# A change to a kernel

A Trainium2 kernel in Tile. Each change is traced through the code before it is run; then its result is given, and at the end why.

## The inputs

From the reference program:

~~~python
kernel_name = 'mk_gnn_resnorm_d1_gnn_128_8f17db'
def setup_inputs(seed: int = 0):
    np.random.seed(seed)
    _w = jnp.asarray
    def _rec_inputs():
        import jax
        import jax.numpy as jnp
        _gk = jax.random.key(seed)
        x = -0.0008691 + 1 * jax.random.normal(jax.random.fold_in(_gk, 1), (50000, 128), jnp.float32)
        _s = jax.random.randint(jax.random.fold_in(_gk, 2), (800000,), 0, 50000, jnp.int32)
        _d = jax.random.randint(jax.random.fold_in(_gk, 3), (800000,), 0, 50000, jnp.int32)
        _loop = jnp.arange(50000, dtype=jnp.int32)
        src = jnp.concatenate([_s, _d, _loop])
        dst = jnp.concatenate([_d, _s, _loop])
        _o = jnp.argsort(dst, stable=True)
        src = src[_o]
        dst = dst[_o]
        edge_type_2 = jax.random.randint(jax.random.fold_in(_gk, 12), (1650000,), 0, 2, jnp.int32)
        return x, src, dst, edge_type_2
    x, src, dst, edge_type_2 = _rec_inputs()
    def _L0_gnn_setup():
        import jax, jax.numpy as jnp
        import numpy as np
        IN_DIM = 128
        OUT_DIM = 128
        N_NODES = 10000
        N_EDGES = 640000
        key = jax.random.key(seed)
        ks = jax.random.split(key, 9)
        X = jax.random.normal(ks[0], (N_NODES, IN_DIM), dtype=jnp.float32)
        edge_index = jax.random.randint(ks[1], (2, N_EDGES), 0, N_NODES, dtype=jnp.int64)
        edge_types = jax.random.randint(ks[2], (N_EDGES,), 0, 2, dtype=jnp.int64)
        s = 1.0 / np.sqrt(IN_DIM)
        W_data = jax.random.uniform(ks[3], (OUT_DIM, IN_DIM), minval=-s, maxval=s, dtype=jnp.float32)
        b_data = jax.random.uniform(ks[4], (OUT_DIM,), minval=-s, maxval=s, dtype=jnp.float32)
        W_control = jax.random.uniform(ks[5], (OUT_DIM, IN_DIM), minval=-s, maxval=s, dtype=jnp.float32)
        b_control = jax.random.uniform(ks[6], (OUT_DIM,), minval=-s, maxval=s, dtype=jnp.float32)
        W_self = jax.random.uniform(ks[7], (OUT_DIM, IN_DIM), minval=-s, maxval=s, dtype=jnp.float32)
        b_self = jax.random.uniform(ks[8], (OUT_DIM,), minval=-s, maxval=s, dtype=jnp.float32)
        return {'X': X, 'edge_index': edge_index, 'edge_types': edge_types, 'W_data': W_data, 'b_data': b_data, 'W_control': W_control, 'b_control': b_control, 'W_self': W_self, 'b_self': b_self}
    _L0_gnn_all = _L0_gnn_setup()
    _L0_gnn_in = {k: v for k, v in _L0_gnn_all.items() if k in ('W_data', 'b_data', 'W_control', 'b_control', 'W_self', 'b_self', )}
    del _L0_gnn_all
    return {
        "x": x,
        "src": src,
        "dst": dst,
        "edge_type_2": edge_type_2,
        "L0_gnn_W_data": _L0_gnn_in["W_data"],
        "L0_gnn_b_data": _L0_gnn_in["b_data"],
        "L0_gnn_W_control": _L0_gnn_in["W_control"],
        "L0_gnn_b_control": _L0_gnn_in["b_control"],
        "L0_gnn_W_self": _L0_gnn_in["W_self"],
        "L0_gnn_b_self": _L0_gnn_in["b_self"],
    }
~~~

## The kernel

This version passes the check below.

~~~python
import numpy as np
from contextlib import ExitStack
from itertools import zip_longest
import concourse.bacc as bacc
import concourse.bass as bass
import concourse.tile as tile
from concourse import mybir
from concourse._compat import with_exitstack
from concourse.bass_utils import run_bass_kernel_spmd
from concourse.masks import make_identity
F32 = mybir.dt.float32
BF16 = mybir.dt.bfloat16
U8 = mybir.dt.uint8
I32 = mybir.dt.int32
AF = mybir.ActivationFunctionType
ALU = mybir.AluOpType
AX = mybir.AxisListType
SP = mybir.EngineType.SP
DVE = mybir.EngineType.DVE
ACT = mybir.EngineType.Activation
N = 50000
D = 128
ROW = 4 * D
E = 1650000
P = 128
EPS = 1e-5
CH = 128
DST_PAD = 65536
R = 12
W = 60
Q = 2
PASS = 6
B = 112
C = R * Q
F = 43
TURNS = (34, 35)
S = sum(TURNS)
LOADS = 3
BEGIN = (0, -(-Q * TURNS[0] // 4) * 4)
X = BEGIN[1] + -(-Q * TURNS[1] // 4) * 4
R1 = R + 1
C1 = Q * R1
SIZES = [P] * R
SIZE = sum(SIZES)
CE = Q * SIZE
BE = CE + Q * (F + S)
NBLK = 2 + (E - CE) // BE
REST = E - CE - (NBLK - 2) * BE
REST_ROWS = [min(n, max(0, REST - q * SIZE - sum(SIZES[:r]))) for q in range(Q) for r, n in enumerate(SIZES)]
RCH = sum(n > 0 for n in REST_ROWS)
assert len(SIZES) == R and sum(REST_ROWS) == REST
GB = 10
GROUPS = -(-NBLK // GB)
GC = GB * C1
AHEAD = 2
SLOTS = 10
RAHEAD = 5
LOOP = 2048.0
COLS = 256
U = 35
CPP = -(-(-(-E // CH) + U) // P)
NCH = CPP * P
EPAD = NCH * CH
BIG = 16384.0
NB = 125
BLOCKS = N // NB
G = 8
BGROUPS = BLOCKS // G
QB = -(-BLOCKS // P)
assert NB * BLOCKS == N and G * BGROUPS == BLOCKS and (QB * P) % G == 0 and NCH < BIG
TBL = GROUPS * GB
GS = GB * Q
SPAN = 4
WIDE = SPAN * B
WG = -(-NBLK // SPAN)
CLAMPED = "it was clamped to this"
def plain(b):
    return b == 0 or b >= NBLK - 1
def row_bcast(ap, n=P):
    return bass.AP(tensor=ap.tensor, offset=ap.offset, ap=[[0, n], *ap.ap])
def straight(ctx, tc, c, x, x_t, edges_t, edges_f, src_x, dst_first, first_p, out):
    nc = tc.nc
    keep = ctx.enter_context(tc.tile_pool(name="keep", bufs=1))
    keep_ps = ctx.enter_context(tc.tile_pool(name="keep_ps", bufs=1, space=bass.MemoryType.PSUM))
    dram = ctx.enter_context(tc.tile_pool(name="vdram", bufs=2, space=bass.MemoryType.DRAM))
    eds = ctx.enter_context(tc.tile_pool(name="eds", bufs=2))
    ohp = ctx.enter_context(tc.tile_pool(name="ohp", bufs=AHEAD + 1))
    gat = ctx.enter_context(tc.tile_pool(name="gat", bufs=SLOTS))
    fil = ctx.enter_context(tc.tile_pool(name="fil", bufs=2))
    stp = ctx.enter_context(tc.tile_pool(name="stp", bufs=3))
    ps = ctx.enter_context(tc.tile_pool(name="ps", bufs=4, space=bass.MemoryType.PSUM))
    ps_r = ctx.enter_context(tc.tile_pool(name="ps_r", bufs=1, space=bass.MemoryType.PSUM))
    ps_l = ctx.enter_context(tc.tile_pool(name="ps_l", bufs=1, space=bass.MemoryType.PSUM))
    ps_o = ctx.enter_context(tc.tile_pool(name="ps_o", bufs=1, space=bass.MemoryType.PSUM))
    ctx.enter_context(tc.manual_schedule())
    idx0 = keep.tile([P, C1], I32, name="idx0")
    nc.sync.dma_start(idx0, edges_t[:, :C1])
    num = keep.tile([P, 2 * W], F32, name="num")
    nc.gpsimd.iota(num, pattern=[[1, 2 * W]], base=0, channel_multiplier=0,
                   allow_small_or_imprecise_dtypes=True)
    FILL = Q * F + C1
    small = keep_ps.tile([P, 2 * W + F + 2 * FILL + 2], F32, name="small")
    num_ps, rank_no_ps = small[:, :2 * W], small[:, 2 * W:2 * W + F]
    lists = [small[:, 2 * W + F + i * FILL:][:, :FILL] for i in range(2)]
    sums_at = [small[:Q * F, 2 * W + F + 2 * FILL + i:][:, :1] for i in range(2)]
    ones_b = keep.tile([P, P], BF16, name="ones_b")
    nc.vector.memset(ones_b, 1.0)
    below = keep.tile([P, P], BF16, name="below")
    nc.gpsimd.affine_select(out=below, in_=ones_b, pattern=[[1, P]], compare_op=ALU.is_gt, fill=0.0,
                            base=0, channel_multiplier=-1)
    nc.vector.tensor_copy(num_ps, num)
    rank_no = keep.tile([P, F], F32, name="rank_no")
    nc.vector.tensor_scalar(rank_no, num[:, :F], -LOOP, None, op0=ALU.add)
    nc.vector.tensor_copy(rank_no_ps, rank_no)
    node_no = keep.tile([Q * F, 2 * P], F32, name="node_no")
    nc.gpsimd.iota(node_no, pattern=[[1, 2 * P]], base=0, channel_multiplier=0,
                   allow_small_or_imprecise_dtypes=True)
    to_row = keep.tile([P, 2, P], BF16, name="to_row")
    nc.vector.memset(to_row, 0.0)
    for t in range(2):
        nc.vector.memset(to_row[:, t, t:t + 1], 1.0)
    bias = keep.tile([3, D], F32, name="bias")
    for i, b in enumerate((c["b_data"], c["b_ctrl"], c["b_self"])):
        nc.scalar.dma_start(bias[i:i + 1, :], row_bcast(b, 1))
    loads = {}
    col_g, rk_g, stay_g, v_g, cb_g, vp_g, vd_g = {}, {}, {}, {}, {}, {}, {}
    stats = keep.tile([P, 2, 2, GROUPS], F32, name="stats")
    nc.vector.memset(stats, 0.0)
    loops = keep.tile([P, GROUPS], F32, name="loops")
    one_g = {}
    def load_edges(g):
        t = eds.tile([1, GB * X], I32, name="one_g")
        nc.sync.dma_start(t, src_x[None, g * GB * X:(g + 1) * GB * X])
        one_g[g] = t
        t = eds.tile([P, 3, GB, C1], I32, name="sdt", bufs=1)
        nc.sync.dma_start(t.rearrange("p m b c -> p (m b c)"), edges_t[:, g * 3 * GC:(g + 1) * 3 * GC])
        f = eds.tile([GS, 3, F], I32, name="sdt_f", bufs=1)
        nc.sync.dma_start(f.rearrange("s m f -> s (m f)"), edges_f[g * GS:(g + 1) * GS, :])
        loads[g] = {n: t[:, m] for m, n in enumerate("sdt")} | {n + "f": f[:, m] for m, n in enumerate("sdt")}
    load_edges(0)
    BL = TBL
    first_i = keep.tile([P, BL, Q], I32, name="first_i")
    nc.sync.dma_start(first_i.rearrange("p b q -> p (b q)"), row_bcast(dst_first))
    base = keep.tile([P, BL, 1], F32, name="base")
    nc.vector.tensor_scalar(base, first_i[:, :, 0:1], 0.0, float(N - B), op0=ALU.max, op1=ALU.min)
    nc.vector.memset(base[:, 0:1, :], 0.0)
    nc.vector.memset(base[:, NBLK - 1:, :], float(N - B))
    begin = keep.tile([P, BL, Q], F32, name="begin")
    nc.vector.tensor_tensor(begin, first_i, base.to_broadcast([P, BL, Q]), op=ALU.subtract)
    nc.vector.tensor_scalar(begin, begin, 0.0, float(B - W), op0=ALU.max, op1=ALU.min)
    two_p = keep.tile([GS, 2, GROUPS], I32, name="two_p")
    nc.sync.dma_start(two_p, first_p.rearrange("s (m g) -> s m g", m=2))
    base_p = keep.tile([GS, GROUPS], F32, name="base_p")
    nc.vector.tensor_scalar(base_p, two_p[:, 1, :], 0.0, float(N - B), op0=ALU.max, op1=ALU.min)
    begin_p = keep.tile([GS, GROUPS], F32, name="begin_p")
    nc.vector.tensor_tensor(begin_p, two_p[:, 0, :], base_p, op=ALU.subtract)
    nc.vector.tensor_scalar(begin_p, begin_p, 0.0, float(B - W), op0=ALU.max, op1=ALU.min)
    nc.vector.tensor_tensor(begin_p, begin_p, base_p, op=ALU.add)
    wide = keep.tile([1, WG, SPAN], F32, name="wide")
    bases_f = keep.tile([1, WG * SPAN], F32, name="bases_f")
    nc.vector.memset(bases_f, float(N - B))
    nc.vector.tensor_copy(bases_f[:, :NBLK], base[0:1, :NBLK, 0])
    first_of_span = bases_f.rearrange("o (w s) -> o w s", s=SPAN)
    nc.vector.tensor_scalar(wide, first_of_span[:, :, 0:1].to_broadcast([1, WG, SPAN]), float(N - WIDE), None, op0=ALU.min)
    within = keep.tile([1, WG, SPAN], F32, name="within")
    nc.vector.tensor_tensor(within, first_of_span, wide, op=ALU.subtract)
    at_i = keep.tile([1, WG * SPAN, 4], I32, name="at_i")
    nc.vector.tensor_copy(at_i[:, :NBLK, :Q], begin[0:1, :NBLK, :])
    nc.vector.tensor_scalar(at_i[:, :, 3], within.rearrange("o w s -> o (w s)"), 0.0, float(WIDE - B), op0=ALU.max, op1=ALU.min)
    nc.vector.tensor_tensor(begin, begin, base.to_broadcast([P, BL, Q]), op=ALU.add)
    base_i = keep.tile([1, WG, 2 * SPAN], I32, name="base_i")
    nc.vector.tensor_scalar(base_i[:, :, 0], wide[:, :, 0], 4.0, None, op0=ALU.mult)
    nc.vector.tensor_scalar(base_i[:, :, 1:1 + SPAN], first_of_span, float(ROW), None, op0=ALU.mult)
    shift = keep.tile([1, NBLK], F32, name="shift")
    nc.vector.memset(shift, 0.0)
    nc.vector.tensor_tensor(shift[:, 1:], base[0:1, 1:NBLK, 0], base[0:1, :NBLK - 1, 0], op=ALU.subtract)
    nc.vector.tensor_scalar(at_i[:, :NBLK, 2], shift, 0.0, float(B), op0=ALU.max, op1=ALU.min)
    RING = 3
    sums = [keep.tile([P, 3, 2 * B], F32, name=f"sums{i}") for i in range(RING)]
    def clear_sums():
        for t in sums:
            nc.vector.memset(t, 0.0)
            nc.vector.memset(t[0:3, 2, :], 1.0)
            nc.vector.memset(t[0:2, 2, :], 0.0)
    def columns_of(d, t, first, name):
        rel = eds.tile(list(d.shape), F32, name="rel" + name, bufs=1)
        for r, a, f in first(rel, d):
            nc.vector.tensor_tensor(r, a, f, op=ALU.subtract)
        col = eds.tile(list(d.shape), F32, name="col" + name, bufs=1 if name else 2)
        nc.vector.tensor_scalar(col, t, 0.0, float(W), op0=ALU.not_equal, op1=ALU.mult)
        nc.vector.tensor_tensor(col, col, rel, op=ALU.add)
        return col, rel
    def check(d, rel, at, name):
        chk = eds.tile(list(d.shape), F32, name="chk" + name, bufs=1)
        nc.vector.scalar_tensor_tensor(chk, d, float(DST_PAD), rel, op0=ALU.is_lt, op1=ALU.mult)
        axes = AX.XY if len(d.shape) == 3 else AX.X
        nc.vector.tensor_reduce(at[0], chk, axes, ALU.min)
        nc.vector.tensor_reduce(at[1], chk, axes, ALU.max)
    def packed(src, col, name):
        lim = eds.tile(list(col.shape), F32, name="lim" + name, bufs=1)
        nc.vector.tensor_scalar(lim, col, 0.0, float(COLS - 1), op0=ALU.max, op1=ALU.min)
        v = eds.tile(list(col.shape), F32, name="v" + name)
        nc.vector.scalar_tensor_tensor(v, src, float(COLS), lim, op0=ALU.mult, op1=ALU.add)
        return v
    def columns(g):
        a = loads.pop(g)
        first = begin[:, g * GB:(g + 1) * GB, :]
        steps = "p b (q r) -> p b q r"
        def first_of(rel, d):
            yield (rel.rearrange(steps, r=R1), d.rearrange(steps, r=R1),
                   first[:, :, :, None].to_broadcast([P, GB, Q, R1]))
        def first_of_f(rel, d):
            yield rel, d, begin_p[:, g:g + 1].to_broadcast([GS, F])
        h = eds.tile([P, GB, Q, R1], BF16, name="h_loop", bufs=1)
        nc.vector.memset(h, 0.0)
        nc.vector.tensor_tensor(h[:, :, :, :R], a["s"].rearrange(steps, r=R1)[:, :, :, :R],
                                a["d"].rearrange(steps, r=R1)[:, :, :, :R], op=ALU.is_equal)
        rank = ps_r.tile([P, GB * Q, R1], F32, name="rank")
        hs_ = h.rearrange("p b q r -> p (b q) r")
        nc.tensor.matmul(rank, below, hs_, start=True, stop=False)
        for r in range(R):
            nc.tensor.matmul(rank[:, :, r + 1:], ones_b, hs_[:, :, r:r + 1].to_broadcast([P, GB * Q, R - r]),
                             start=False, stop=r == R - 1)
        col, rel = columns_of(a["d"], a["t"], first_of, "")
        check(a["d"], rel, [stats[:, 0, m, g:g + 1] for m in range(2)], "")
        col_f, rel_f = columns_of(a["df"], a["tf"], first_of_f, "_f")
        check(a["df"], rel_f, [stats[:GS, 1, m, g:g + 1] for m in range(2)], "_f")
        v = packed(a["s"], col, "")
        v_f = packed(a["sf"], col_f, "_f")
        cb = eds.tile([P, GB, C1], F32, name="cb")
        nc.vector.tensor_scalar(cb, a["t"], 0.0, float(P), op0=ALU.not_equal, op1=ALU.mult)
        nc.vector.tensor_tensor(cb, cb, a["d"], op=ALU.add)
        nc.vector.tensor_tensor(cb, cb, base[:, g * GB:(g + 1) * GB, :].to_broadcast([P, GB, C1]), op=ALU.subtract)
        rk = eds.tile([P, GB, C1], F32, name="rk")
        nc.vector.scalar_tensor_tensor(rk.rearrange("p b c -> p (b c)"), h.rearrange("p b q r -> p (b q r)"), -LOOP,
                                       rank.rearrange("p s r -> p (s r)"), op0=ALU.mult, op1=ALU.add)
        at = Q if g == 0 else 0
        n = (min((g + 1) * GB, NBLK - 1) - g * GB) * Q
        if n > at:
            nc.vector.tensor_reduce(loops[:, g:g + 1], rank[:, at:n, R:], AX.XY, ALU.min)
        else:
            nc.vector.memset(loops[:, g:g + 1], float(F))
        stay = eds.tile([P, GB, C1], F32, name="stay")
        nc.vector.scalar_tensor_tensor(stay, rk, F - LOOP, v, op0=ALU.is_ge, op1=ALU.mult)
        col_g[g], rk_g[g], stay_g[g], cb_g[g], vp_g[g] = col, rk, stay, cb, v_f
        if g == GROUPS - 1:
            idxs[NBLK - 1] = a["s"][:, NBLK - 1 - g * GB, :]
    def spread_out(g):
        vd_g[g] = dram.tile([GS * F], F32, name="vd")
        nc.sync.dma_start(vd_g[g].rearrange("(s f) -> s f", f=F), vp_g.pop(g))
    def spread_in(g):
        v = eds.tile([P, GB, Q, F], F32, name="vf_all")
        nc.sync.dma_start(v.rearrange("p b q f -> p (b q f)"), row_bcast(vd_g.pop(g)))
        v_g[g] = v
    def fill(b):
        if plain(b):
            return
        g, i = divmod(b, GB)
        two = lists[b % 2]
        vf, cb = two[:, :Q * F], two[:, Q * F:]
        nc.vector.tensor_copy(vf, v_g[g][:, i].rearrange("p q f -> p (q f)"))
        nc.vector.tensor_copy(cb, cb_g[g][:, i, :])
        m = fil.tile([P, C1, F], F32, name="m", bufs=1)
        nc.vector.tensor_tensor(m, rk_g[g][:, i, :, None].to_broadcast([P, C1, F]),
                                rank_no_ps[:, None, :].to_broadcast([P, C1, F]), op=ALU.is_equal)
        new = fil.tile([P, C1, F], F32, name="new", bufs=1)
        nc.vector.tensor_tensor(new.rearrange("p (q r) f -> p q r f", r=R1), m.rearrange("p (q r) f -> p q r f", r=R1),
                                vf.rearrange("p (q f) -> p q f", f=F)[:, :, None, :].to_broadcast([P, Q, R1, F]),
                                op=ALU.mult)
        v = fil.tile([P, C1], F32, name="v_new")
        nc.vector.tensor_reduce(v, new, AX.X, ALU.add)
        vi = fil.tile([P, C1], I32, name="vi")
        nc.vector.tensor_tensor(vi, v, stay_g[g][:, i, :], op=ALU.add)
        idx = fil.tile([P, C1], I32, name="idx", bufs=RAHEAD + 2)
        nc.vector.tensor_single_scalar(idx, vi, COLS.bit_length() - 1, op=ALU.logical_shift_right)
        nc.vector.scalar_tensor_tensor(col_g[g][:, i, :], idx, -float(COLS), vi, op0=ALU.mult, op1=ALU.add)
        idxs[b] = idx
        old = fil.tile([P, C1, F], F32, name="old", bufs=1)
        nc.vector.tensor_tensor(old, m, cb[:, :, None].to_broadcast([P, C1, F]), op=ALU.mult)
        by = fil.tile([P, Q, F], BF16, name="by")
        with nc.allow_low_precision(reason="whole numbers below 256, one of them not 0"):
            nc.vector.tensor_reduce(by, old.rearrange("p (q r) f -> p q f r", r=R1), AX.X, ALU.add)
        bys[b] = by
    def left_out_columns(b):
        if not plain(b):
            pc = sums_at[b % 2]
            nc.tensor.matmul(pc, bys.pop(b).rearrange("p q f -> p (q f)"), ones_b[:, 0:1], start=True, stop=True)
            pcs[b] = pc
    def left_out_matrix(b):
        if not plain(b):
            z = fil.tile([Q * F, 2, P], BF16, name="z", bufs=RAHEAD + 1)
            at = fil.tile([Q * F, 1], F32, name="at")
            nc.vector.tensor_copy(at, pcs.pop(b))
            nc.vector.tensor_scalar(z.rearrange("p t n -> p (t n)"), node_no, at, None, op0=ALU.is_equal)
            zs[b] = z
    def left_out_numbers(b):
        if not plain(b):
            z = zs.pop(b)
            pl = ps_l.tile([P, 3, P], F32, name="pl")
            nc.tensor.matmul(pl[:, :2, :].rearrange("p t n -> p (t n)"), ones_b[:Q * F, :],
                             z.rearrange("p t n -> p (t n)"), start=True, stop=True)
            for t in range(2):
                nc.tensor.matmul(pl[:, 2, :], to_row[:Q * F, t, :], z[:, t, :], start=t == 0, stop=t == 1)
            pls[b] = pl
    def left_out_rows(b):
        if not plain(b):
            rows = pls[b][:, :2, :B]
            nc.vector.tensor_tensor(rows, rows, xTs[b][:, None, :].to_broadcast([P, 2, B]), op=ALU.mult)
    def chunks_of(b, q):
        n = RCH if b == NBLK - 1 else C if b < NBLK else 0
        return range(q * R, max(q * R, min((q + 1) * R, n)))
    def column(k):
        return k // R * R1 + k % R
    def steps_of(b):
        return [q for q in range(Q) if len(chunks_of(b, q))]
    def passes_of(b):
        for p in range(C // PASS):
            q = p * PASS // R
            yield q, [k for k in chunks_of(b, q) if k // PASS == p]
    idxs = {0: idx0}
    bys, pcs, zs, pls, bases, ats, ys = {}, {}, {}, {}, {}, {}, {}
    ohs, cnts, accs, xTs, pos, hs, mvs, sds, os_ = {}, {}, {}, {}, {}, {}, {}, {}, {}
    x_t_bytes = x_t.bitcast(U8)
    out_bytes = out.rearrange("n d -> (n d)").bitcast(U8)
    wides, places = {}, {}
    def window(b):
        if b % SPAN:
            return
        n = min(SPAN, NBLK - b)
        w = b // SPAN
        _, regs = nc.values_load_multi_w_load_instructions(
            base_i[0:1, w, :1 + n], engines=[SP], min_val=0, max_val=(N - B) * ROW,
            skip_runtime_bounds_check_because=CLAMPED)
        for i in range(n):
            bases[b + i] = regs[1 + i]
        at = nc.s_assert_within(regs[0], 0, (N - WIDE) * 4, skip_runtime_bounds_check_because=CLAMPED)
        xw = stp.tile([P, WIDE], F32, name="xw")
        nc.sync.dma_start(xw.bitcast(U8), x_t_bytes[:, bass.ds(at, 4 * WIDE)])
        wides[w] = xw
    def positions(b):
        _, regs = nc.values_load_multi_w_load_instructions(
            at_i[0:1, b, :], engines=[DVE], min_val=0, max_val=WIDE - B, skip_runtime_bounds_check_because=CLAMPED)
        tops = [B - W] * Q + [B, WIDE - B]
        places[b] = [nc.s_assert_within(r, 0, top, skip_runtime_bounds_check_because=CLAMPED)
                     for r, top in zip(regs, tops)]
        xT = stp.tile([P, B], F32, name="xT", bufs=5)
        nc.vector.tensor_copy(xT, wides[b // SPAN][:, bass.ds(places[b][3], B)])
        xTs[b] = xT
    def onehot(b):
        g, i = divmod(b, GB)
        oh = ohp.tile([P, C1, 2 * W], F32, name="oh")
        nc.vector.tensor_tensor(oh, col_g[g][:, i, :, None].to_broadcast([P, C1, 2 * W]),
                                num_ps[:, None, :].to_broadcast([P, C1, 2 * W]), op=ALU.is_equal)
        ohs[b] = oh
    def counts(b):
        cnt = ohp.tile([P, Q, 2 * W], BF16, name="cnt")
        with nc.allow_low_precision(reason="whole numbers up to R1"):
            nc.vector.tensor_reduce(cnt, ohs[b].rearrange("p (q r) w -> p q w r", r=R1), AX.X, ALU.add)
        cnts[b] = cnt
    ROW_SLOTS = AHEAD + 2
    RANGE = dict(min_val=0, max_val=(N - 1) * ROW, skip_runtime_bounds_check_because="where a node's row is")
    x_bytes = x.rearrange("n d -> (n d)").bitcast(U8)[None, :]
    fetched = [[tc.alloc_semaphore(f"fetched{j}_{i}") for i in range(ROW_SLOTS)] for j in range(2)]
    def offsets(b):
        if not plain(b):
            g, i = divmod(b, GB)
            ats[b] = stp.tile([1, X], I32, name="at_x", bufs=AHEAD + 2)
            nc.vector.tensor_scalar(ats[b], one_g[g][:, i * X:(i + 1) * X], float(ROW), None, op0=ALU.mult)
    def part_of(n, part):
        return -(-n * part // (4 * LOADS)) * 4 if part < LOADS else n
    def single_rows(b, part):
        if part == 0:
            ys[b] = stp.tile([S, Q, D], F32, name="yx", bufs=ROW_SLOTS)
        both = []
        for j, (eng, dma) in enumerate(((SP, nc.sync), (ACT, nc.scalar))):
            n = Q * TURNS[j]
            k0, k1 = part_of(n, part), part_of(n, part + 1)
            at = BEGIN[j]
            _, rows = nc.values_load_multi_w_load_instructions(ats[b][0:1, at + k0:at + k1], engines=[eng], **RANGE)
            both.append([(dma, fetched[j][b % ROW_SLOTS], *divmod(k0 + k, TURNS[j]), sum(TURNS[:j]), row)
                         for k, row in enumerate(rows)])
        for pair in zip_longest(*both):
            for dma, sem, q, k, at, row in filter(None, pair):
                copy = dma.dma_start(ys[b][at + k:at + k + 1, q, :].bitcast(U8), x_bytes[:, bass.ds(row, ROW)])
                copy.then_inc(sem, 16)
                tc.no_tile_sem_insts.add(copy.ins.name)
                tc.add_to_no_dep_group(f"single{b}", copy.ins)
    def rows_fetched(b):
        times = len(range(b % ROW_SLOTS or ROW_SLOTS, b + 1, ROW_SLOTS))
        for j in range(2):
            wait = nc.tensor.wait_ge(fetched[j][b % ROW_SLOTS], 16 * Q * TURNS[j] * times)
        tc.declare_fence(wait.ins, group=f"single{b}")
    landed = [tc.alloc_semaphore(f"landed{i}") for i in range(SLOTS)]
    seen = [0] * SLOTS
    pass_no = [0]
    x_rows = x.bitcast(U8)
    def gathers(b, ks):
        i = pass_no[0] % SLOTS
        pass_no[0] += 1
        y = gat.tile([P, PASS, D], F32, name="y")
        for k in ks:
            r = REST_ROWS[k] if b == NBLK - 1 else SIZES[k % R]
            copy = nc.gpsimd.indirect_dma_start(
                out=y[:r, k % PASS, :].bitcast(U8), out_offset=None, in_=x_rows,
                in_offset=bass.IndirectOffsetOnAxis(ap=idxs[b][:r, column(k):column(k) + 1], axis=0))
            copy.then_inc(landed[i], 16)
            tc.no_tile_sem_insts.add(copy.ins.name)
            tc.add_to_no_dep_group(f"rows{b}_{ks[0]}", copy.ins)
        seen[i] += 16 * len(ks)
        wait = nc.tensor.wait_ge(landed[i], seen[i])
        tc.declare_fence(wait.ins, group=f"rows{b}_{ks[0]}")
        return y
    def products(b, q, ks):
        y = gathers(b, ks)
        of_step = chunks_of(b, q)
        if ks[0] == of_step[0]:
            accs[b, q] = ps.tile([P, 3, W], F32, name="acc")
        acc = accs[b, q]
        for k in ks:
            r = REST_ROWS[k] if b == NBLK - 1 else SIZES[k % R]
            nc.tensor.matmul(acc[:, :2, :].rearrange("p t w -> p (t w)"), y[:r, k % PASS, :], ohs[b][:r, column(k), :],
                             start=k == of_step[0], stop=plain(b) and k == of_step[-1])
        if ks[-1] == of_step[-1]:
            if not plain(b):
                if q == 0:
                    rows_fetched(b)
                nc.tensor.matmul(acc[:, :2, :].rearrange("p t w -> p (t w)"), ys[b][:, q, :],
                                 ohs[b][:S, q * R1 + R, :], start=False, stop=True)
            for t in range(2):
                nc.tensor.matmul(acc[:, 2, :], to_row[:, t, :], cnts[b][:, q, t * W:(t + 1) * W],
                                 start=t == 0, stop=t == 1)
    def add(b, q):
        part = sums[b % RING][:, :, bass.ds(places[b][q], W)]
        nc.vector.tensor_tensor(part, accs.pop((b, q)), part, op=ALU.add)
    def begin_sums(b):
        part = sums[b % RING][:, :, :B]
        if b == 0:
            return
        old = sums[(b - 1) % RING][:, :, bass.ds(places[b][2], B)]
        if plain(b):
            nc.vector.tensor_copy(part, old)
        else:
            nc.vector.tensor_tensor(part, pls.pop(b)[:, :, :B], old, op=ALU.add)
    def layer(b):
        a = sums[b % RING]
        both = ps_o.tile([B, 2, D], F32, name="po")
        po, xT = both[:, 0, :], xTs.pop(b)
        nc.tensor.transpose(both[:, 1, :], xT, c["ident"])
        nc.tensor.matmul(po, xT, c["wselfT"], start=True, stop=False)
        nc.tensor.matmul(po, a[0:3, 2, :B], bias, start=False, stop=False)
        for t in range(2):
            nc.tensor.matmul(po, a[:, t, :B], c["wmsgT"][:, t * D:(t + 1) * D], start=False, stop=t == 1)
        pos[b] = both
    def moments(b):
        h = stp.tile([B, D], F32, name="h", bufs=4)
        po = pos.pop(b)
        nc.vector.tensor_copy(h, po[:, 1, :])
        nc.vector.scalar_tensor_tensor(h, po[:, 0, :], 0.0, h, op0=ALU.max, op1=ALU.add)
        st = stp.tile([B, 6], F32, name="st")
        nc.vector.bn_stats(st, h)
        if b % 2 == 0:
            mvs[b // 2] = stp.tile([B, 2, 2], F32, name="mv")
        mv = mvs[b // 2][:, b % 2, :]
        nc.vector.bn_aggr(mv, st)
        hs[b] = h
    def pair(b):
        return range(b // 2 * 2, b + 1) if b % 2 == 1 or b == NBLK - 1 else ()
    def root(bs):
        sd = stp.tile([B, 2], F32, name="sd")
        nc.scalar.activation(sd[:, :len(bs)], mvs[bs[0] // 2][:, :len(bs), 1], AF.Sqrt, bias=c["eps"][:B, :])
        sds[bs[0] // 2] = sd
    def store(bs):
        mv = mvs.pop(bs[0] // 2)
        rstd = stp.tile([B, 2], F32, name="rstd")
        nc.vector.reciprocal(rstd[:, :len(bs)], sds.pop(bs[0] // 2)[:, :len(bs)])
        for i, b in enumerate(bs):
            o = stp.tile([B, D], F32, name="o", bufs=4)
            nc.vector.tensor_scalar(o, hs.pop(b), mv[:, i, 0:1], rstd[:, i:i + 1], op0=ALU.subtract, op1=ALU.mult)
            os_[b] = o
    def store_rows(b):
        rows = out_bytes[bass.ds(bases.pop(b), B * ROW)].rearrange("(p e) -> p e", e=ROW)
        nc.sync.dma_start(rows, os_.pop(b).bitcast(U8))
    def find_bad():
        ones = keep.tile([P, 1], F32, name="ones")
        nc.vector.memset(ones, 1.0)
        mm = keep.tile([P, 2], F32, name="mm")
        nc.vector.tensor_reduce(mm[:, 0:1], stats[:, :, 0, :], AX.XY, ALU.min)
        nc.vector.tensor_reduce(mm[:, 1:2], stats[:, :, 1, :], AX.XY, ALU.max)
        bad = keep.tile([P, 3], F32, name="bad")
        least = keep.tile([P, 1], F32, name="least")
        nc.vector.tensor_reduce(least, loops, AX.X, ALU.min)
        nc.vector.tensor_scalar(bad[:, 2:3], least, float(F), None, op0=ALU.is_lt)
        nc.vector.tensor_scalar(bad[:, 0:1], mm[:, 0:1], 0.0, None, op0=ALU.is_lt)
        nc.vector.tensor_scalar(bad[:, 1:2], mm[:, 1:2], float(W), None, op0=ALU.is_ge)
        gap = keep.tile([1, 5], F32, name="gap")
        nc.vector.tensor_reduce(gap[:, 3:4], within.rearrange("o w s -> o (w s)")[:, :NBLK], AX.X, ALU.min)
        nc.vector.tensor_reduce(gap[:, 4:5], within.rearrange("o w s -> o (w s)")[:, :NBLK], AX.X, ALU.max)
        nc.vector.tensor_scalar(gap[:, 3:4], gap[:, 3:4], 0.0, None, op0=ALU.is_lt)
        nc.vector.tensor_scalar(gap[:, 4:5], gap[:, 4:5], float(WIDE - B), None, op0=ALU.is_gt)
        nc.vector.tensor_reduce(gap[:, 0:1], shift, AX.X, ALU.min)
        nc.vector.tensor_reduce(gap[:, 1:2], shift, AX.X, ALU.max)
        nc.vector.tensor_scalar(gap[:, 0:1], gap[:, 0:1], 0.0, None, op0=ALU.is_lt)
        nc.vector.tensor_scalar(gap[:, 1:2], gap[:, 1:2], float(B), None, op0=ALU.is_gt)
        pb = ps_o.tile([B, 2, D], F32, name="po")[:, 0, :]
        nc.tensor.matmul(pb[:3, 0:1], bad, ones, start=True, stop=True)
        both = keep.tile([3, 1], F32, name="both")
        nc.vector.tensor_copy(both, pb[:3, 0:1])
        pc = ps_o.tile([B, 2, D], F32, name="po")[:, 0, :]
        nc.tensor.matmul(pc[:1, 0:1], both, ones[:3, 0:1], start=True, stop=True)
        nc.vector.tensor_copy(gap[:, 2:3], pc[:1, 0:1])
        total = keep.tile([1, 1], F32, name="total")
        nc.vector.tensor_reduce(total, gap, AX.X, ALU.add)
        nc.vector.tensor_copy(c["bad"], total)
    for b in range(1, AHEAD + 1):
        offsets(b)
    columns(0)
    spread_out(0)
    spread_in(0)
    window(0)
    fill(1)
    left_out_columns(1)
    left_out_matrix(1)
    positions(0)
    onehot(0)
    counts(0)
    clear_sums()
    fill(2)
    for b in range(1, AHEAD):
        onehot(b)
        counts(b)
        for part in range(LOADS):
            single_rows(b, part)
    made, fresh = 2, [2]
    ready = []
    for b in range(NBLK + 1):
        if b == NBLK - 1:
            find_bad()
        if b + 3 < NBLK:
            window(b + 3)
        g, i = divmod(b, GB)
        if i == 0 and g + 1 < GROUPS:
            load_edges(g + 1)
        if i == 2 and g + 1 < GROUPS:
            spread_out(g + 1)
        if i == 3 and g + 1 < GROUPS:
            spread_in(g + 1)
        if b > 0:
            add(b - 1, steps_of(b - 1)[-1])
        if b < NBLK:
            begin_sums(b)
        offsets(b + AHEAD + 1)
        if b + AHEAD < NBLK:
            onehot(b + AHEAD)
            counts(b + AHEAD)
        last = steps_of(b)[-1:]
        for q, (step, ks) in enumerate(passes_of(b)):
            if ks:
                products(b, step, ks)
            if q == 0:
                due, fresh = fresh, range(made + 1, min(b + RAHEAD, made + 2, NBLK - 1) + 1)
                made += len(fresh)
                for f in due:
                    left_out_columns(f)
                for f in fresh:
                    fill(f)
            if q == 1 and b > 0:
                layer(b - 1)
            if q == 1:
                left_out_numbers(b + 1)
            if ks and step not in last and ks[-1] == chunks_of(b, step)[-1]:
                add(b, step)
            if q == 1 and b > 0:
                moments(b - 1)
            if q == 1:
                for f in due:
                    left_out_matrix(f)
            if q == 1 and b + 1 < NBLK:
                positions(b + 1)
                left_out_rows(b + 1)
            if q == 2 and i == 1 and g + 1 < GROUPS:
                columns(g + 1)
            if q == 1 and b > 1 and pair(b - 2):
                store(pair(b - 2))
                ready.extend(pair(b - 2))
            if q < LOADS and not plain(b + AHEAD):
                single_rows(b + AHEAD, q)
            if q == 3 and b > 0 and pair(b - 1):
                root(pair(b - 1))
            if q == 3 and ready:
                store_rows(ready.pop(0))
    store(pair(NBLK - 1))
    for b in (*ready, *pair(NBLK - 1)):
        store_rows(b)
def general(ctx, tc, c, x, src, dst, etype, out):
    nc = tc.nc
    ident, eps, wmsgT, wselfT = c["ident"], c["eps"], c["wmsgT"], c["wselfT"]
    const = ctx.enter_context(tc.tile_pool(name="gen", bufs=1))
    dram = ctx.enter_context(tc.tile_pool(name="dram", bufs=1, space=bass.MemoryType.DRAM))
    table = dram.tile([N, 2 * D], F32, name="table")
    cext = dram.tile([2, NCH], F32, name="cext")
    bounds = dram.tile([2, QB * P], I32, name="bounds")
    node = const.tile([P, NB], F32, name="node")
    nc.gpsimd.iota(node, pattern=[[1, NB]], base=0, channel_multiplier=0,
                   allow_small_or_imprecise_dtypes=True)
    base = const.tile([P, BLOCKS], F32, name="base")
    nc.gpsimd.iota(base, pattern=[[NB, BLOCKS]], base=0, channel_multiplier=0,
                   allow_small_or_imprecise_dtypes=True)
    bmsg = const.tile([P, 2, D], F32, name="bmsg")
    bself = const.tile([P, D], F32, name="bself")
    nc.sync.dma_start(bmsg[:, 0, :], row_bcast(c["b_data"]))
    nc.sync.dma_start(bmsg[:, 1, :], row_bcast(c["b_ctrl"]))
    nc.sync.dma_start(bself, row_bcast(c["b_self"]))
    first_t = const.tile([1, QB * P], I32, name="first_t")
    last_t = const.tile([1, QB * P], I32, name="last_t")
    most_t = const.tile([1, QB * P // G], I32, name="most_t")
    with tc.tile_pool(name="tab", bufs=2) as tab, \
            tc.tile_pool(name="rng", bufs=2) as rng, \
            tc.tile_pool(name="rng1", bufs=1) as rng1, \
            tc.tile_pool(name="tab_ps", bufs=2, space=bass.MemoryType.PSUM) as tab_ps:
        cmm = rng1.tile([P, 2, CPP], F32, name="cmm")
        dst_c = dst.rearrange("(p c e) -> p c e", p=P, e=CH)
        PART = 26
        for c0 in range(0, CPP, PART):
            c1 = min(c0 + PART, CPP)
            d_sb = rng.tile([P, PART, CH], I32, name="d_sb")
            nc.scalar.dma_start(d_sb[:, :c1 - c0, :], dst_c[:, c0:c1, :])
            nc.vector.tensor_reduce(cmm[:, 0, c0:c1], d_sb[:, :c1 - c0, :], AX.X, ALU.min)
            nc.vector.tensor_reduce(cmm[:, 1, c0:c1], d_sb[:, :c1 - c0, :], AX.X, ALU.max)
        nc.scalar.dma_start(cext.rearrange("m (p c) -> p m c", p=P), cmm)
        lo = rng1.tile([P, QB], F32, name="lo")
        hi = rng1.tile([P, QB], F32, name="hi")
        nc.gpsimd.iota(lo, pattern=[[P * NB, QB]], base=0, channel_multiplier=NB,
                       allow_small_or_imprecise_dtypes=True)
        nc.vector.tensor_scalar(hi, lo, float(NB), None, op0=ALU.add)
        PIECES = 8
        W = NCH // PIECES
        part_f = rng1.tile([P, QB, PIECES], F32, name="part_f")
        part_l = rng1.tile([P, QB, PIECES], F32, name="part_l")
        for i in range(PIECES):
            ext = rng.tile([P, 2, W], F32, name="ext")
            for m in range(2):
                nc.scalar.dma_start(ext[:, m, :], row_bcast(cext[m, i * W:(i + 1) * W]))
            num_f = rng.tile([P, W], F32, name="num_f")
            nc.gpsimd.iota(num_f, pattern=[[1, W]], base=i * W - int(BIG), channel_multiplier=0,
                           allow_small_or_imprecise_dtypes=True)
            num_l = rng.tile([P, W], F32, name="num_l")
            nc.gpsimd.iota(num_l, pattern=[[1, W]], base=i * W + 1, channel_multiplier=0,
                           allow_small_or_imprecise_dtypes=True)
            for q in range(QB):
                s_f = rng.tile([P, W], F32, name="s_f")
                nc.vector.scalar_tensor_tensor(s_f, ext[:, 1, :], lo[:, q:q + 1], num_f,
                                               op0=ALU.is_ge, op1=ALU.mult)
                nc.vector.tensor_reduce(part_f[:, q, i:i + 1], s_f, AX.X, ALU.min)
                s_l = rng.tile([P, W], F32, name="s_l")
                nc.vector.scalar_tensor_tensor(s_l, ext[:, 0, :], hi[:, q:q + 1], num_l,
                                               op0=ALU.is_lt, op1=ALU.mult)
                nc.vector.tensor_reduce(part_l[:, q, i:i + 1], s_l, AX.X, ALU.max)
        fl = rng1.tile([P, 2, QB], F32, name="fl")
        nc.vector.tensor_reduce(fl[:, 0, :], part_f, AX.X, ALU.min)
        nc.vector.tensor_reduce(fl[:, 1, :], part_l, AX.X, ALU.max)
        fl_i = rng1.tile([P, 2, QB], I32, name="fl_i")
        nc.vector.tensor_scalar(fl_i[:, 0, :], fl[:, 0, :], BIG, None, op0=ALU.add)
        nc.vector.tensor_copy(fl_i[:, 1, :], fl[:, 1, :])
        with nc.allow_non_contiguous_dma(reason="a few numbers"):
            for m in range(2):
                nc.scalar.dma_start(bounds[m].rearrange("(q p) -> p q", p=P), fl_i[:, m, :])
        nc.scalar.dma_start(first_t, bounds[0:1, :])
        nc.scalar.dma_start(last_t, bounds[1:2, :])
        span = rng1.tile([1, QB * P], F32, name="span")
        nc.vector.tensor_tensor(span, last_t, first_t, op=ALU.subtract)
        nc.vector.tensor_reduce(most_t, span.rearrange("o (g j) -> o g j", j=G), AX.X, ALU.max)
        J = 10
        rows = P * J
        def messages(x_sb, y_sb, np_, js):
            for j0 in range(0, js, 2):
                n = min(2, js - j0)
                pt = tab_ps.tile([P, 2, P], F32, name="pt")
                for j in range(n):
                    nc.tensor.transpose(pt[:, j, :np_], x_sb[:np_, j0 + j, :], ident[:np_, :np_])
                xT = tab.tile([P, 2, P], F32, name="xT")
                nc.scalar.copy(xT[:, :n, :np_], pt[:, :n, :np_])
                py = tab_ps.tile([P, 2, 2 * D], F32, name="py")
                for j in range(n):
                    nc.tensor.matmul(py[:np_, j, :], xT[:, j, :np_], wmsgT, start=True, stop=True)
                    nc.vector.tensor_tensor(y_sb[:np_, j0 + j, :], py[:np_, j, :],
                                            bmsg[:np_].rearrange("p t d -> p (t d)"), op=ALU.add)
        for r0 in range(0, N, rows):
            n = min(rows, N - r0)
            np_, js = (P, J) if n == rows else (n, 1)
            assert np_ <= P
            x_sb = tab.tile([P, J, D], F32, name="x_sb")
            nc.sync.dma_start(x_sb[:np_, :js, :],
                              x[r0:r0 + n, :].rearrange("(p j) d -> p j d", j=js))
            y_sb = tab.tile([P, J, 2 * D], F32, name="y_sb")
            messages(x_sb, y_sb, np_, js)
            nc.sync.dma_start(table[r0:r0 + n, :].rearrange("(p j) d -> p j d", j=js),
                              y_sb[:np_, :js, :])
    table_rows = table.rearrange("n (t d) -> (n t) d", t=2)
    grp = ctx.enter_context(tc.tile_pool(name="grp", bufs=2))
    idxp = ctx.enter_context(tc.tile_pool(name="idxp", bufs=G))
    ohp = ctx.enter_context(tc.tile_pool(name="ohp", bufs=2))
    gat = ctx.enter_context(tc.tile_pool(name="gat", bufs=2 * U))
    ps = ctx.enter_context(tc.tile_pool(name="ps", bufs=2, space=bass.MemoryType.PSUM))
    ps_t = ctx.enter_context(tc.tile_pool(name="ps_t", bufs=2, space=bass.MemoryType.PSUM))
    CHUNK_OK = "the search for it gives no other number"
    def unit(first, lo_col, acc_ps, started):
        def load(ap, name):
            t = idxp.tile([P, U], I32, name=name)
            nc.sync.dma_start(t, ap[bass.ds(first * CH, U * CH)].rearrange("(p k) -> p k", k=U))
            return t
        s, t, d = load(src, "s"), load(etype, "t"), load(dst, "d")
        ctl = idxp.tile([P, U], F32, name="ctl")
        nc.vector.tensor_scalar(ctl, t, 0.0, None, op0=ALU.not_equal)
        idx = idxp.tile([P, U], I32, name="idx")
        nc.vector.scalar_tensor_tensor(idx, s, 2.0, ctl, op0=ALU.mult, op1=ALU.add)
        rel = idxp.tile([P, U], F32, name="rel")
        nc.vector.tensor_scalar(rel, d, lo_col, None, op0=ALU.subtract)
        oh = ohp.tile([P, U, NB], F32, name="oh")
        nc.vector.tensor_tensor(oh, rel[:, :, None].to_broadcast([P, U, NB]),
                                node[:, None, :].to_broadcast([P, U, NB]), op=ALU.is_equal)
        for k in range(U):
            y = gat.tile([P, D], F32, name="y")
            nc.gpsimd.indirect_dma_start(
                out=y, out_offset=None, in_=table_rows,
                in_offset=bass.IndirectOffsetOnAxis(ap=idx[:, k:k + 1], axis=0))
            nc.tensor.matmul(acc_ps, oh[:, k, :], y, start=not started and k == 0, stop=k == U - 1)
    with tc.For_i(0, BGROUPS, 1) as g:
        x_g = grp.tile([NB, G, D], F32, name="x_g")
        nc.scalar.dma_start(x_g, x[bass.ds(g * (G * NB), G * NB), :].rearrange("(j p) d -> p j d", p=NB))
        lo_g = grp.tile([P, G], F32, name="lo_g")
        nc.vector.tensor_copy(lo_g, base[:, bass.ds(g * G, G)])
        acc = grp.tile([NB, G, D], F32, name="acc")
        for j in range(G):
            first = nc.values_load(first_t[0:1, bass.ds(g * G + j, 1)], engines=[SP], min_val=0,
                                   max_val=NCH - U, skip_runtime_bounds_check_because=CHUNK_OK)
            px = ps_t.tile([P, NB], F32, name="px")
            nc.tensor.transpose(px, x_g[:, j, :], ident[:NB, :NB])
            xT_b = grp.tile([P, NB], F32, name="xT_b")
            nc.scalar.copy(xT_b, px)
            pa = ps.tile([NB, D], F32, name="pa")
            nc.tensor.matmul(pa, xT_b, wselfT, start=True, stop=False)
            unit(first, lo_g[:, j:j + 1], pa, True)
            nc.vector.tensor_tensor(acc[:, j, :], pa, bself[:NB, :], op=ALU.add)
        most = nc.values_load(most_t[0:1, bass.ds(g, 1)], min_val=-NCH, max_val=NCH,
                              skip_runtime_bounds_check_because=CHUNK_OK)
        with tc.If(most > U):
            with tc.For_i(0, G, 1) as j:
                lo_j = grp.tile([P, 1], F32, name="lo_j")
                nc.vector.tensor_copy(lo_j, lo_g[:, bass.ds(j, 1)])
                b = g * G + j
                f = nc.values_load(first_t[0:1, bass.ds(b, 1)], min_val=0, max_val=NCH - U,
                                   skip_runtime_bounds_check_because=CHUNK_OK)
                e = nc.values_load(last_t[0:1, bass.ds(b, 1)], min_val=0, max_val=NCH - U,
                                   skip_runtime_bounds_check_because=CHUNK_OK)
                with tc.For_i(f + U, e, U) as c:
                    pr = ps.tile([NB, D], F32, name="pr")
                    c = nc.s_assert_within(c, 0, NCH - U, skip_runtime_bounds_check_because=CHUNK_OK)
                    unit(c, lo_j, pr, False)
                    nc.vector.tensor_tensor(acc[:, bass.ds(j, 1), :], acc[:, bass.ds(j, 1), :],
                                            pr[:, None, :], op=ALU.add)
        h = grp.tile([NB, G, D], F32, name="h")
        nc.vector.scalar_tensor_tensor(h, acc, 0.0, x_g, op0=ALU.max, op1=ALU.add)
        mv = grp.tile([NB, G, 2], F32, name="mv")
        for j in range(G):
            st = grp.tile([NB, 6], F32, name="st")
            nc.vector.bn_stats(st, h[:, j, :])
            nc.vector.bn_aggr(mv[:, j, :], st)
        sd = grp.tile([NB, G], F32, name="sd")
        nc.scalar.activation(sd, mv[:, :, 1], AF.Sqrt, bias=eps[:NB, :])
        rstd = grp.tile([NB, G], F32, name="rstd")
        nc.vector.reciprocal(rstd, sd)
        o = grp.tile([NB, G, D], F32, name="o")
        for j in range(G):
            nc.vector.tensor_scalar(o[:, j, :], h[:, j, :], mv[:, j, 0:1], rstd[:, j:j + 1],
                                    op0=ALU.subtract, op1=ALU.mult)
        nc.sync.dma_start(out[bass.ds(g * (G * NB), G * NB), :].rearrange("(j p) d -> p j d", p=NB), o)
@with_exitstack
def gnn_resnorm(
    ctx: ExitStack,
    tc: tile.TileContext,
    x: bass.AP,
    x_t: bass.AP,
    edges_t: bass.AP,
    edges_f: bass.AP,
    src_x: bass.AP,
    dst_first: bass.AP,
    first_p: bass.AP,
    src: bass.AP,
    dst: bass.AP,
    etype: bass.AP,
    w_data: bass.AP,
    b_data: bass.AP,
    w_ctrl: bass.AP,
    b_ctrl: bass.AP,
    w_self: bass.AP,
    b_self: bass.AP,
    out: bass.AP,
):
    nc = tc.nc
    const = ctx.enter_context(tc.tile_pool(name="const", bufs=1))
    ident = const.tile([P, P], F32, name="ident")
    make_identity(nc, ident)
    eps = const.tile([P, 1], F32, name="eps")
    nc.vector.memset(eps, EPS)
    wmsgT = const.tile([P, 2 * D], F32, name="wmsgT")
    wselfT = const.tile([P, D], F32, name="wselfT")
    w_all = const.tile([P, 3, D], F32, name="w_all")
    with tc.tile_pool(name="wts_ps", bufs=3, space=bass.MemoryType.PSUM) as wts_ps:
        for i, (w, o) in enumerate(((w_data, wmsgT[:, :D]), (w_ctrl, wmsgT[:, D:]), (w_self, wselfT))):
            w_sb = w_all[:, i, :]
            nc.scalar.dma_start(w_sb, w)
            pw = wts_ps.tile([P, D], F32, name="pw")
            nc.tensor.transpose(pw, w_sb, ident)
            nc.scalar.copy(o, pw)
    bad = const.tile([1, 1], I32, name="bad")
    c = dict(ident=ident, eps=eps, wmsgT=wmsgT, wselfT=wselfT, bad=bad,
             b_data=b_data, b_ctrl=b_ctrl, b_self=b_self)
    with ExitStack() as own:
        straight(own, tc, c, x, x_t, edges_t, edges_f, src_x, dst_first, first_p, out)
    found = nc.values_load(bad, min_val=0, max_val=4 * P,
                           skip_runtime_bounds_check_because="a count of at most 3 * P + 2")
    with tc.If(found > 0):
        with ExitStack() as own:
            general(own, tc, c, x, src, dst, etype, out)
_FLOATS = ["x", "L0_gnn_W_data", "L0_gnn_b_data", "L0_gnn_W_control", "L0_gnn_b_control",
           "L0_gnn_W_self", "L0_gnn_b_self"]
def kernel(**inputs):
    arrays = {k: np.ascontiguousarray(inputs[k], dtype=np.float32) for k in _FLOATS}
    lists, fillers = [], []
    for k, pad in (("src", 0), ("dst", DST_PAD), ("edge_type_2", 0)):
        a = np.asarray(inputs[k], dtype=np.int32)
        arrays[k] = np.pad(a, (0, EPAD - E), constant_values=pad)
        a = np.pad(a, (0, CE + (TBL - 1) * BE - E), constant_values=pad)
        rest = a[CE:].reshape(TBL - 1, BE)
        steps = rest.reshape(TBL - 1, Q, SIZE + F + S)
        cols = np.full((TBL, Q, R1, P), pad, np.int32)
        for r, n in enumerate(SIZES):
            at = sum(SIZES[:r])
            cols[0, :, r, :n] = a[:CE].reshape(Q, SIZE)[:, at:at + n]
            cols[1:, :, r, :n] = steps[:, :, at:at + n]
            cols[NBLK - 1, :, r, :n] = rest[NBLK - 2, :CE].reshape(Q, SIZE)[:, at:at + n]
        cols[1:NBLK - 1, :, R, :S] = steps[:NBLK - 2, :, SIZE + F:]
        fills = np.full((TBL, Q, F), pad, np.int32)
        fills[1:NBLK - 1] = steps[:NBLK - 2, :, SIZE:SIZE + F]
        ones = np.full((TBL, X), pad, np.int32)
        single = steps[:, :, SIZE + F:]
        for j, n in enumerate(TURNS):
            ones[1:, BEGIN[j]:BEGIN[j] + Q * n] = single[:, :, sum(TURNS[:j]):][:, :, :n].reshape(TBL - 1, Q * n)
        firsts = np.ascontiguousarray(cols[:, :, 0, 0])
        lists.append(cols.reshape(TBL * C1, P).T.reshape(P, GROUPS, GC))
        fillers.append(fills.reshape(TBL * Q, F))
        if k == "src":
            arrays["src_x"] = ones.reshape(-1)
        if k == "dst":
            arrays["dst_first"] = firsts.reshape(-1)
            both = np.stack([firsts, np.repeat(firsts[:, :1], Q, 1)]).reshape(2, GROUPS, GS)
            arrays["first_p"] = np.ascontiguousarray(both.transpose(2, 0, 1).reshape(GS, 2 * GROUPS))
    arrays["edges_t"] = np.ascontiguousarray(np.stack(lists, axis=2).reshape(P, GROUPS * 3 * GC))
    arrays["edges_f"] = np.ascontiguousarray(np.concatenate(fillers, axis=1))
    arrays["x_t"] = np.ascontiguousarray(arrays["x"].T)
    nc = bacc.Bacc("TRN2", target_bir_lowering=False, num_devices=1)
    ap = {k: nc.dram_tensor(f"in_{k}", a.shape, mybir.dt.from_np(a.dtype), kind="ExternalInput").ap()
          for k, a in arrays.items()}
    out = nc.dram_tensor("out_0", (N, D), F32, kind="ExternalOutput").ap()
    with tile.TileContext(nc) as tc:
        gnn_resnorm(tc, ap["x"], ap["x_t"], ap["edges_t"], ap["edges_f"], ap["src_x"], ap["dst_first"], ap["first_p"],
                    ap["src"], ap["dst"], ap["edge_type_2"],
                    ap["L0_gnn_W_data"], ap["L0_gnn_b_data"], ap["L0_gnn_W_control"],
                    ap["L0_gnn_b_control"], ap["L0_gnn_W_self"], ap["L0_gnn_b_self"], out)
    r = run_bass_kernel_spmd(nc, [{f"in_{k}": a for k, a in arrays.items()}], core_ids=[0])
    return r.results[0]["out_0"]
~~~

## The check

Each version is built for the chip and then run in the instruction-level simulator with its race detector on. The run must end, and the outputs must be finite and agree with the reference within bounds. A version can fail by a data race, a semaphore race, a deadlock, NaN or inf, wrong values, a read of memory that it has not written, or a refusal by the build. The simulator fills memory that was never written with NaN and refuses most reads of bytes that still belong to an earlier tile. Tile gives a tile its slot at its first write; tiles of one tag take their slots in the order in which the code first writes them, while other ready work may be reordered; a deadlock over slots is found when the kernel is built. The race detector takes semaphore waits and drains, with what follows from them, as order. Queue order serves between TensorE's matmuls and transposes, except in the row-tile case below; on another engine it does not order a compute instruction's write after an earlier compute instruction's read, whatever the distance. It also counts as data races, when nothing orders them, two engines on one PSUM bank and 32-partition quadrant, reads included; two matmuls from different row tiles of one tiling mode into one bank and quadrant; and two Pool instructions in which different Q7 cores both read or both write the same 16 partitions, the cores being counted from each operand's start partition. A wait on an engine's compute instruction covers its earlier compute instructions. Most reads of SBUF or PSUM bytes last written under another tensor's name are refused, padding included.

## Change 1, to the kernel above

~~~diff
--- before.py
+++ after.py
@@ -360,7 +360,15 @@
     ROW_SLOTS = AHEAD + 2
     RANGE = dict(min_val=0, max_val=(N - 1) * ROW, skip_runtime_bounds_check_because="where a node's row is")
     x_bytes = x.rearrange("n d -> (n d)").bitcast(U8)[None, :]
-    fetched = [[tc.alloc_semaphore(f"fetched{j}_{i}") for i in range(ROW_SLOTS)] for j in range(2)]
+    FLIGHT, RINGS = 3, 3
+    fetched = [[[tc.alloc_semaphore(f"fetched{j}_{i}_{r}") for r in range(RINGS)] for i in range(ROW_SLOTS)]
+               for j in range(2)]
+    def ring_of(k):
+        return k // FLIGHT % RINGS
+    def fetched_by(j, b, r, end):
+        before = len(range(b % ROW_SLOTS or ROW_SLOTS, b, ROW_SLOTS))
+        n = sum(ring_of(k) == r for k in range(Q * TURNS[j]))
+        return 16 * (before * n + sum(ring_of(k) == r for k in range(end)))
     def offsets(b):
         if not plain(b):
             g, i = divmod(b, GB)
@@ -377,18 +385,23 @@
             k0, k1 = part_of(n, part), part_of(n, part + 1)
             at = BEGIN[j]
             _, rows = nc.values_load_multi_w_load_instructions(ats[b][0:1, at + k0:at + k1], engines=[eng], **RANGE)
-            both.append([(dma, fetched[j][b % ROW_SLOTS], *divmod(k0 + k, TURNS[j]), sum(TURNS[:j]), row)
-                         for k, row in enumerate(rows)])
+            both.append([(dma, j, k0 + k, row) for k, row in enumerate(rows)])
         for pair in zip_longest(*both):
-            for dma, sem, q, k, at, row in filter(None, pair):
-                copy = dma.dma_start(ys[b][at + k:at + k + 1, q, :].bitcast(U8), x_bytes[:, bass.ds(row, ROW)])
-                copy.then_inc(sem, 16)
+            for dma, j, n, row in filter(None, pair):
+                q, k = divmod(n, TURNS[j])
+                at = sum(TURNS[:j]) + k
+                copy = dma.dma_start(ys[b][at:at + 1, q, :].bitcast(U8), x_bytes[:, bass.ds(row, ROW)])
+                sems = fetched[j][b % ROW_SLOTS]
+                if n % FLIGHT == 0 and n >= 2 * FLIGHT:
+                    r = ring_of(n - 2 * FLIGHT)
+                    copy._wait_ge(sems[r], fetched_by(j, b, r, n))
+                copy.then_inc(sems[ring_of(n)], 16)
                 tc.no_tile_sem_insts.add(copy.ins.name)
                 tc.add_to_no_dep_group(f"single{b}", copy.ins)
     def rows_fetched(b):
-        times = len(range(b % ROW_SLOTS or ROW_SLOTS, b + 1, ROW_SLOTS))
         for j in range(2):
-            wait = nc.tensor.wait_ge(fetched[j][b % ROW_SLOTS], 16 * Q * TURNS[j] * times)
+            for r, sem in enumerate(fetched[j][b % ROW_SLOTS]):
+                wait = nc.tensor.wait_ge(sem, fetched_by(j, b, r, Q * TURNS[j]))
         tc.declare_fence(wait.ins, group=f"single{b}")
     landed = [tc.alloc_semaphore(f"landed{i}") for i in range(SLOTS)]
     seen = [0] * SLOTS
~~~

### Trace

**Step 1, the hunks.**
- Hunk 1 replaces `fetched[j][i]` (2 x 4 semaphores) with `fetched[j][i][r]` (2 x 4 x 3). It adds `FLIGHT`, `RINGS`, `ring_of` and `fetched_by`.
- Hunk 2, in `single_rows`: the list now carries `(dma, j, k0 + k, row)`. The destination in `ys[b]` (tag `yx`, 4 slots, [69, 2, 128]) is recomputed. A semaphore wait is put on some SP and ACT row copies, and the increment goes to a ring's semaphore.
- Hunk 2 also, in `rows_fetched`: six TensorE waits replace two; the fence is declared on the last.

**Step 2, semaphore supply.** The count goes from 8 to 24. With 10 `landed` and Tile's 27 that is 61. The Trainium skill gives 256 per NeuronCore, and although the runtime's share is not printed, 16 more leaves wide room.

**Step 3, destinations.** Before, `divmod(k0 + k, TURNS[j])` gave q and k, and the row was `sum(TURNS[:j]) + k`. Now `q, k = divmod(n, TURNS[j])`, `at = sum(TURNS[:j]) + k`, and the slice is `ys[b][at:at + 1, q, :]`. For j=0, n=0 gives row 0, q 0; n=34 gives row 0, q 1; n=67 gives row 33, q 1. For j=1, n=0 gives row 34, q 0; n=69 gives row 68, q 1. All 69 x 2 rows are written once each. The outer `n = Q * TURNS[j]` is shadowed only after both lists are built, and the comprehension is evaluated on the spot, so no stale name is read.

**Step 4, part limits.** `part_of(68, ·)` is 0, 24, 48, 68 and `part_of(70, ·)` is 0, 24, 48, 70. `k0 + k` therefore runs through 0..67 and 0..69 in order on each queue, across the three calls. `zip_longest` interleaves the two queues without changing the order on either.

**Step 5, increments per ring.** `ring_of(k)` is `k // 3 % 3`. For j=0 the groups are 0..22, the last holding n=66 and 67. Ring 0 has groups 0,3,..,21: 24 copies. Ring 1 has 1,4,..,22: 7*3+2 = 23. Ring 2 has 2,..,20: 21. The sum is 68. For j=1 the groups are 0..23, the last holding only n=69: 24, 24 and 22, sum 70. `fetched_by(j, b, r, Q * TURNS[j])` uses the same predicate, so the TensorE targets are exactly all increments through block b.

**Step 6, the count of earlier blocks.** `before = len(range(b % 4 or 4, b, 4))`. b=1 gives 0, b=4 gives range(4,4) = 0, b=5 gives 1, b=8 gives range(4,8,4) = 1. The middle block b=250 gives range(2,250,4) = 62. NBLK is 2 + 1646928 // 3296 = 501, so the last non-plain block is 499: range(3,499,4) = 124. Its final ring-0 target is 16*24*125 = 48000, below the 136000 that the single semaphore reached. Are all blocks issued once? The prologue issues b=1; the loop issues b+2 for b=0..497, that is 2..499, at passes 0, 1 and 2. `passes_of` yields four passes for every block. No block is skipped or doubled.

**Step 7, can an issuing wait be unreachable?** A wait is placed at n=6: ring_of(0)=0, target `fetched_by(j,1,0,6)` = 16*3 = 48. Issued on ring 0 before it: n=0,1,2, which is 48. At n=9: ring_of(3)=1, target 48, issued 48. At n=15: ring_of(9)=0, target counts 0..2 and 9..11 = 96, all already issued. At n=24, the start of part 1: group 8, ring of group 6 = 0, groups 0,3,6, target 144. At n=66 (group 22): ring of group 20 = 2, 21 copies, 336. At n=69, j=1: ring of group 21 = 0, 24 copies, 384. The waiting copy itself belongs to group g, while the awaited ring holds g-2, g-5 and so on, never g. No copy waits for itself or for a later one. The awaited transfers need nothing further from their queue: DMA engines do not wait on semaphores, only the issuing sequencer does. SP and ACT do not wait for each other here either. No cycle arises.

**Step 8, can different increments meet one wait?** The Trainium skill on DMA warns that two DMAs in flight on one semaphore may fill each other's count. On ring r, group g-2 has three copies in flight together, and the wait asks for every increment issued so far, so a partial mix cannot reach it. Could group g+1, next on that ring, contribute? It is issued on the same queue after the copy that carries the wait. Group g-5 was awaited at group g-3. The wait is met only by the full set.

**Step 9, across the slot's reuse.** The last two groups of block b are not awaited by their issuing engine. Block b+4 uses the same three semaphores. Could its increments satisfy TensorE's wait for b, or leave SP's n=6 wait ambiguous? The same `b % ROW_SLOTS` selects the semaphores, and `yx` has 4 slots. The writes of `ys[b+4]` must follow the release of `ys[b]`, whose readers are the matmuls with `ys[b][:, q, :]`. `rows_fetched(b)` stands before the q=0 one on TensorE. Thus all six waits of block b precede any increment of b+4, on both SP and ACT, since both write the tile. At n=6 of block b+4 the base `before * n` is fully landed.

**Step 10, TensorE side.** Six `nc.tensor.wait_ge` stand in a row and the fence is on the last. A sequencer in order passes the earlier five first, so the group `single{b}` is complete by the fence. `ring` targets cover every copy, hence no row is read unlanded. For block b=1 the targets are 384, 368, 336 and 384, 384, 352, which match step 5.

**Step 11, legality of the wait on the copy.** `copy._wait_ge` puts a wait on a DMA instruction that also carries an increment. Would Tile need its own wait on the same instruction? The slot's WAR wait falls on n=0, which has no manual wait; later copies see an already observed tick, n=24 and n=48 included. How the builder merges a manual wait with its own is not printed and remains an open risk. The wait is issued by the sequencer of SP or ACT, where semaphore waits are ordinary.

**Step 12, effect on neighbours.** SP now stalls between row copies, delaying `window`, `store_rows` and `load_edges`; ACT delays `root`. All awaited transfers read only DRAM `x` and write a slot already granted, so the delay ends. Removed waits: two per block, replaced by six of equal total coverage.

**Step 13, forecast.** No fault follows from the printed lines. The riskiest new access is the reuse of a ring's semaphore while earlier copies may be in flight. It is closed by `copy._wait_ge(sems[r], fetched_by(j, b, r, n))` within a block and by the slot release of `yx` between blocks. The remaining doubt is the builder's treatment of the manual wait. The version should pass.

Verdict before the run: it passes the check (chance of passing: 85 in 100).

### Result

The version passed the check. It also gave the right result on a Trainium2 chip.

## Why change 1 passed

A near version failed with a semaphore race:

~~~text
SemaphoreRace: Activation (I-444) waits for semaphore $105 fetched1_1 >= 90, which can be met part-way through Activation (I-432) (incremented it to 16), Activation (I-434) (incremented it to 32), Activation (I-436) (incremented it to 48), Activation (I-438) (incremented it to 64), Activation (I-440) (incremented it to 80), Activation (I-442) (incremented it to 96): on hardware the wait may pass before all of it has landed.
~~~

From that version to this one (the hunks that bear on the fault; one other is left out):

~~~diff
--- before.py
+++ after.py
@@ -359,8 +359,15 @@
         cnts[b] = cnt
     ROW_SLOTS = AHEAD + 2
-    FLIGHT = 6
     RANGE = dict(min_val=0, max_val=(N - 1) * ROW, skip_runtime_bounds_check_because="where a node's row is")
     x_bytes = x.rearrange("n d -> (n d)").bitcast(U8)[None, :]
-    fetched = [[tc.alloc_semaphore(f"fetched{j}_{i}") for i in range(ROW_SLOTS)] for j in range(2)]
+    FLIGHT, RINGS = 3, 3
+    fetched = [[[tc.alloc_semaphore(f"fetched{j}_{i}_{r}") for r in range(RINGS)] for i in range(ROW_SLOTS)]
+               for j in range(2)]
+    def ring_of(k):
+        return k // FLIGHT % RINGS
+    def fetched_by(j, b, r, end):
+        before = len(range(b % ROW_SLOTS or ROW_SLOTS, b, ROW_SLOTS))
+        n = sum(ring_of(k) == r for k in range(Q * TURNS[j]))
+        return 16 * (before * n + sum(ring_of(k) == r for k in range(end)))
     def offsets(b):
         if not plain(b):
@@ -381,19 +386,21 @@
             at = BEGIN[j]
             _, rows = nc.values_load_multi_w_load_instructions(ats[b][0:1, at + k0:at + k1], engines=[eng], **RANGE)
-            past = n * (times_of(b) - 1)
-            both.append([(dma, fetched[j][b % ROW_SLOTS], *divmod(k0 + k, TURNS[j]), sum(TURNS[:j]), row,
-                          16 * (past + k0 + k) - FLIGHT if k0 + k >= FLIGHT else 0)
-                         for k, row in enumerate(rows)])
+            both.append([(dma, j, k0 + k, row) for k, row in enumerate(rows)])
         for pair in zip_longest(*both):
-            for dma, sem, q, k, at, row, due in filter(None, pair):
-                copy = dma.dma_start(ys[b][at + k:at + k + 1, q, :].bitcast(U8), x_bytes[:, bass.ds(row, ROW)])
-                if due > 0:
-                    copy._wait_ge(sem, due)
-                copy.then_inc(sem, 16)
+            for dma, j, n, row in filter(None, pair):
+                q, k = divmod(n, TURNS[j])
+                at = sum(TURNS[:j]) + k
+                copy = dma.dma_start(ys[b][at:at + 1, q, :].bitcast(U8), x_bytes[:, bass.ds(row, ROW)])
+                sems = fetched[j][b % ROW_SLOTS]
+                if n % FLIGHT == 0 and n >= 2 * FLIGHT:
+                    r = ring_of(n - 2 * FLIGHT)
+                    copy._wait_ge(sems[r], fetched_by(j, b, r, n))
+                copy.then_inc(sems[ring_of(n)], 16)
                 tc.no_tile_sem_insts.add(copy.ins.name)
                 tc.add_to_no_dep_group(f"single{b}", copy.ins)
     def rows_fetched(b):
         for j in range(2):
-            wait = nc.tensor.wait_ge(fetched[j][b % ROW_SLOTS], 16 * Q * TURNS[j] * times_of(b))
+            for r, sem in enumerate(fetched[j][b % ROW_SLOTS]):
+                wait = nc.tensor.wait_ge(sem, fetched_by(j, b, r, Q * TURNS[j]))
         tc.declare_fence(wait.ins, group=f"single{b}")
     landed = [tc.alloc_semaphore(f"landed{i}") for i in range(SLOTS)]
~~~

The riskiest place is the wait put on a row copy while that queue's own copies are in flight. Several unordered DMAs that share a semaphore make any count below their sum ambiguous; this rule is the message's, and the Trainium skill's DMA page says the same, since engines finish independently and a later DMA's increments can fill an earlier one's count.

The near version asked for `16 * (past + k0 + k) - FLIGHT`. At block 1, n=6, that is 96 - 6 = 90 on `fetched1_1`. Six Activation copies, I-432 to I-442, raise it to 96, so 90 falls between 80 and 96, and I-444 can pass part-way through them.

Here `ring_of` gives three semaphores in turn, and the target `fetched_by(j, b, r, n)` counts every copy already issued on ring r. At n=6 it is 48 on ring 0, exactly copies 0, 1 and 2. The next ring-0 copy is n=9, issued on the same queue after the one that waits. The same holds at n=9 (ring 1, 48) and n=15 (ring 0, 96). Between blocks, TensorE's waits for the full per-ring counts come before the reads of `ys[b]`, and the reuse of its slot comes after those reads. The race check accepted this, and the chip run was right.

The trace in hindsight. Step 8 decided it: the awaited ring must deliver everything issued on it, and group g+1 is issued after the copy that waits. Step 9 closed the reuse by block b+4. The ring totals 24, 23, 21 and 24, 24, 22, the targets 48, 96, 144, 336 and 384, and the bound 48000 all recount correctly. The 136000 in step 6 is the SP semaphore's former total (16 * 68 * 125), while Activation's reached 140000 (16 * 70 * 125), and 48000 lies below both. Step 11 rested on a guess about how the builder combines a manual wait with its own, whose lines are not printed; the passing run settles that doubt for this kernel. Step 2 left the runtime's share of semaphores open, and the chip run closes that too.

To carry over. When a change throttles DMAs by a wait on a semaphore that they increment, check that each wait asks for the full sum of the increments it counts, and that every other increment of that semaphore is ordered after the wait or after the increments that the wait counted. A target below the sum of copies in flight together, such as 90 of 96, can be met part-way through several copies.
